# A change to a kernel

A Trainium2 kernel in raw Bass. Each change is traced through the code before it is run; then its result is given, and at the end why.

## The inputs

From the reference program:

~~~python
kernel_name = 'mk_xattn_seq_d4_seqx_r4_c09a52'
~~~

The reference program's inputs, by name, type and shape:

~~~text
x: float32 [8, 112, 256]
ctx_1024: float32 [8, 375, 256]
mask_Bx1xSxS2_ff0: float32 [8, 1, 112, 375]
L0_xattn_sa_ln_g: float32 [256]
L0_xattn_sa_ln_b: float32 [256]
L0_xattn_sa_in_w: float32 [768, 256]
L0_xattn_sa_in_b: float32 [768]
L0_xattn_sa_out_w: float32 [256, 256]
L0_xattn_sa_out_b: float32 [256]
L0_xattn_ca_q_ln_g: float32 [256]
L0_xattn_ca_q_ln_b: float32 [256]
L0_xattn_ca_kv_ln_g: float32 [256]
L0_xattn_ca_kv_ln_b: float32 [256]
L0_xattn_ca_in_w: float32 [768, 256]
L0_xattn_ca_in_b: float32 [768]
L0_xattn_ca_out_w: float32 [256, 256]
L0_xattn_ca_out_b: float32 [256]
L0_xattn_moe_ln_g: float32 [256]
L0_xattn_moe_ln_b: float32 [256]
L0_xattn_router_w: float32 [8, 256]
L0_xattn_router_b: float32 [8]
L0_xattn_e_fc1_w: float32 [8, 1024, 256]
L0_xattn_e_fc1_b: float32 [8, 1024]
L0_xattn_e_fc2_w: float32 [8, 256, 1024]
L0_xattn_e_fc2_b: float32 [8, 256]
L1_xattn_ln1a_g: float32 [256]
L1_xattn_ln1a_b: float32 [256]
L1_xattn_ln1b_g: float32 [256]
L1_xattn_ln1b_b: float32 [256]
L1_xattn_ln2a_g: float32 [256]
L1_xattn_ln2a_b: float32 [256]
L1_xattn_ln2b_g: float32 [256]
L1_xattn_ln2b_b: float32 [256]
L1_xattn_sa_qw: float32 [256, 256]
L1_xattn_sa_qb: float32 [256]
L1_xattn_sa_kw: float32 [256, 256]
L1_xattn_sa_kb: float32 [256]
L1_xattn_sa_vw: float32 [256, 256]
L1_xattn_sa_vb: float32 [256]
L1_xattn_sa_pw: float32 [256, 256]
L1_xattn_sa_pb: float32 [256]
L1_xattn_ca_qw: float32 [256, 256]
L1_xattn_ca_qb: float32 [256]
L1_xattn_ca_kw: float32 [256, 256]
L1_xattn_ca_kb: float32 [256]
L1_xattn_ca_vw: float32 [256, 256]
L1_xattn_ca_vb: float32 [256]
L1_xattn_ca_pw: float32 [256, 256]
L1_xattn_ca_pb: float32 [256]
L1_xattn_m1_w1: float32 [256, 1024]
L1_xattn_m1_b1: float32 [1024]
L1_xattn_m1_w2: float32 [1024, 256]
L1_xattn_m1_b2: float32 [256]
L1_xattn_m2_w1: float32 [256, 1024]
L1_xattn_m2_b1: float32 [1024]
L1_xattn_m2_w2: float32 [1024, 256]
L1_xattn_m2_b2: float32 [256]
L2_xattn_s1: float32 [256]
L2_xattn_wq_c: float32 [256, 16, 64]
L2_xattn_wk_c: float32 [256, 4, 64]
L2_xattn_wv_c: float32 [256, 4, 64]
L2_xattn_wo_c: float32 [1024, 256]
L2_xattn_s2: float32 [256]
L2_xattn_w1_1: float32 [256, 2048]
L2_xattn_w2_1: float32 [1024, 256]
L2_xattn_s3: float32 [256]
L2_xattn_wq_s: float32 [256, 16, 64]
L2_xattn_wk_s: float32 [256, 4, 64]
L2_xattn_wv_s: float32 [256, 4, 64]
L2_xattn_wo_s: float32 [1024, 256]
L2_xattn_s4: float32 [256]
L2_xattn_w1_2: float32 [256, 2048]
L2_xattn_w2_2: float32 [1024, 256]
L3_xattn_ln1_w: float32 [256]
L3_xattn_ln2_w: float32 [256]
L3_xattn_Wq: float32 [256, 1024]
L3_xattn_Wk: float32 [256, 256]
L3_xattn_Wv: float32 [256, 256]
L3_xattn_Wo: float32 [1024, 256]
L3_xattn_Wgate: float32 [256, 1024]
L3_xattn_Wup: float32 [256, 1024]
L3_xattn_Wdown: float32 [1024, 256]
~~~

## The kernel

This version passes the check below. Parts that the changes do not touch are left out, as marked.

~~~python
from contextlib import ExitStack
import numpy as np
import concourse.bass as bass
from concourse import mybir
F32 = mybir.dt.float32
I32 = mybir.dt.int32
F32R = mybir.dt.float32r
ALU = mybir.AluOpType
ACT = mybir.ActivationFunctionType
AX_X = mybir.AxisListType.X
P = 128
B, S, D = 8, 112, 256
# ... lines 13 to 85 left out
        self.nprobs = 8 if self.pairs and dh == 16 else 4
        self.out_at = D if self.out_bank == 6 else 0
        self.pieces = [x for s in sorted(self.plan) for x in self.plan[s]]
        self.bank_of = {x: i % len(self.w_banks) for i, x in enumerate(self.pieces)}
        self.early = [x for s in sorted(self.plan) if s < self.out_step for x in self.plan[s]]
    def bank_at(self, s):
        return (s % 3 if s < 14 else 2 * s - 28) if self.s_banks == 3 else s % self.s_banks
    def in_bank(self, bank, before=None):
        end = len(self.pieces) if before is None else self.pieces.index(before)
        return sum(self.bank_of[x] == bank for x in self.pieces[:end])
class Mlp:
    def __init__(self, name, kind, eps, act, out_bias=None, experts=1):
        self.name, self.kind, self.eps, self.act, self.out_bias, self.experts = name, kind, eps, act, out_bias, experts
BLOCKS = [
    Attn("L0_sa", 16, False, "ln", 1e-5, qkv_bias=True, out_bias=0, reads_ctx=True),
    Attn("L0_ca", 16, True, "ln", 1e-5, norm_ctx=True, qkv_bias=True, out_bias=1),
    Mlp("L0_moe", "ln", 1e-5, "gelu", experts=E),
    Attn("L1_sa", 16, False, "ln", 1e-6, mask="causal", qkv_bias=True, out_bias=2),
    Mlp("L1_m1", "ln", 1e-6, "gelu", out_bias=True),
    Attn("L1_ca", 16, True, "ln", 1e-6, qkv_bias=True, out_bias=3),
    Mlp("L1_m2", "ln", 1e-6, "gelu", out_bias=True),
    Attn("L2_ca", 64, True, "rms", 1e-6, qk="norm"),
    Mlp("L2_m1", "rms", 1e-6, "swiglu"),
    Attn("L2_sa", 64, False, "rms", 1e-6, qk="norm"),
    Mlp("L2_m2", "rms", 1e-6, "swiglu"),
    Attn("L3_ca", 64, True, "rms", 1e-6, norm_ctx=True, mask="input", qk="rope"),
    Mlp("L3_m", "rms", 1e-6, "silu"),
]
NROWS = 4
class Batch:
    def __init__(self, i, o):
        self.i, self.o = i, o
    def __add__(self, k):
        return Batch(self.i, self.o + k)
def parity(m):
    return (m if isinstance(m, int) else m.o) % 2
def pair(m):
    return m // 2 if isinstance(m, int) else m.i + m.o // 2
def starts():
    at = dict(ws=0, hs=0, spread=0, w=0, w0=0, w1=0, w2=0, w3=0, turn=0, pair=0, out=0, xn=0, cn=0, unit=0, masked=0, group=0, o=0, qk=0, ctx=0, mask=0, ff=0, silu=0, clip=0, xt=0, hh=0, wat=0, wml=0)
    rows = []
    for blk in BLOCKS:
        rows.append(dict(at))
        if isinstance(blk, Attn):
            at["w"] += B * len(blk.pieces)
            for w in range(4):
                at[f"w{w}"] += B * blk.in_bank(w)
            at["out"] += B
            at["xn"] += B
            at["cn"] += B * blk.norm_ctx
            at["unit"] += B * blk.units
            at["turn"] += B * blk.units * (not blk.keys_first)
            at["spread"] += B * 2 * (blk.dh == 16 and blk.cross)
            at["pair"] += B * 2 * blk.keys_first
            at["masked"] += B * blk.units * (blk.mask == "causal")
            at["group"] += B * H // HG // blk.wg
            at["o"] += B * blk.no
            at["qk"] += B * bool(blk.qk)
            at["ctx"] += B // 2 * (blk.cross and not blk.ahead or blk.reads_ctx)
            at["mask"] += B // 2 * (blk.mask == "input")
            at["wat"] += 1
        else:
            at["xn"] += B // 2
            at["out"] += B
            if blk.experts > 1:
                at["hh"] += 4
                continue
            at["ws"] += FC
            at["hs"] += B // 2
            at["ff"] += 2 * FC
            at["silu"] += 2 * FC * (blk.act == "silu")
            at["clip"] += 2 * FC * (blk.act == "swiglu")
            at["xt"] += 2
            at["hh"] += 4
            at["wml"] += 1
    rows.append(at)
    return rows
START = starts()
UNITS = [(f, h) for f in range(FC) for h in range(2)]
UNITS[1], UNITS[2] = UNITS[2], UNITS[1]
SOON = 3
def feeds(n):
    return n + 1 < len(BLOCKS) and isinstance(BLOCKS[n + 1], Mlp) and BLOCKS[n + 1].experts == 1
def columns():
    at, n = {}, 0
    def put(name, width):
        nonlocal n
        at[name] = n
        n += width
    for blk in BLOCKS:
        put(blk.name + "_g", DC)
        if blk.kind == "ln":
            put(blk.name + "_b", DC)
        if isinstance(blk, Attn):
            if blk.norm_ctx:
                put(blk.name + "_cg", DC)
                if blk.kind == "ln":
                    put(blk.name + "_cb", DC)
            if blk.qkv_bias:
                for x in "qkv":
                    put(blk.name + "_b" + x, DC)
        elif blk.act == "gelu" and blk.experts == 1:
            put(blk.name + "_b1", FC)
            put(blk.name + "_b2", DC)
    put("mask16", 8)
    put("mask16of64", 4)
    put("mask64", 2)
    put("ident", P)
    put("causal", S)
    put("cosq", 64)
    put("sinq", 64)
    put("cosk", KC * 64)
    put("sink", KC * 64)
    put("earlier", E * E)
    put("upper", S)
    put("ones", S)
    put("fulls", B * S // P)
    put("tiles", NT)
    put("rw", DC * E)
    return at, n
COL, NCOL = columns()
def attn_width(blk):
    return DC * blk.cq * P + 2 * DC * D + blk.cq * D
def mlp_width(blk):
    return DC * FF * (1 if blk.act == "gelu" else 2) + FC * D + (FC if blk.experts > 1 else 0)
def build(nc, x, ctx, mask, consts, rows, b2, rbias, rows_hbm, results_hbm, keys_hbm, values_hbm, attn_w, mlp_w, out):
    with ExitStack() as es:
        def sb(name, shape, dt=F32):
            return es.enter_context(nc.sbuf_tensor(name, shape, dt))
        def sem(name):
            return es.enter_context(nc.semaphore(name))
        X = sb("X", [S, B, D])
        cst = sb("cst", [P, NCOL])
        bias_rows = sb("bias_rows", [P, NROWS, D])
        rb_row = sb("rb_row", [P, B * E])
        craw = sb("craw", [KP, 2, KC, D])
        mask_sb = sb("mask_sb", [S, 2, T])
        xn = sb("xn", [S, D])
        qs = sb("qs", [P, DC, S])
        wat = sb("wat", [P, 5 * FF])
        wml = sb("wml", [P, 8 * FF + 2 * FC])
        vz = sb("vz", [P, 2, KC * H * 32])
        stat = sb("stat", [KP, KC * B, 6])
        ctx_mean, ctx_var = sb("ctx_mean", [KP, KC * B])[:, :], sb("ctx_var", [KP, KC * B])[:, :]
        ctx_rstd = {kind: sb("ctx_rstd_" + kind, [KP, KC * B])[:, :] for kind in ("ln", "rms")}
        var = sb("var", [P, 32])
        rstd = sb("rstd", [P, 32])
        newton = sb("newton", [P, 32])
        negmax = sb("negmax", [S, H])
        rowsum = sb("rowsum", [S, H])
        rinv = sb("rinv", [S, H])
        scratch = sb("scratch", [S, FF])
        xo = scratch[:, 2 * D:4 * D].rearrange("p (t d) -> p t d", t=2)
        sizes = dict(qz=2 * H * S, kT=2 * DC * T, pT=4 * KC * HG * S, probs=6 * 448, ms=2 * 448, oT=8 * S,
                     cn=KC * D, hT=DC * S, cT=DC * T, qt=FF, kt=KC * D, sq=FF)
        arena = sb("arena", [P, sum(sizes.values())])
        view, a0 = {}, 0
        for k, n in sizes.items():
            view[k] = arena[:, a0:a0 + n]
            a0 += n
        qz = view["qz"].rearrange("p (t h s) -> p t h s", t=2, h=H)
        kT = view["kT"].rearrange("p (t c k) -> p t c k", t=2, c=DC)
# ... lines 248 to 267 left out
        xT = in_arena(DC * B * S).rearrange("p (c n) -> p c n", c=DC)
# ... lines 269 to 284 left out
        before = in_arena(E * E, S).rearrange("p (i j) -> p i j", i=E)
# ... lines 286 to 309 left out
        ps = es.enter_context(nc.psum_tensor("ps", [P, 8, 512], F32))
# ... lines 311 to 315 left out
        ident = cs("ident", P)
# ... lines 317 to 325 left out
        out_full, out_done = sem("out_full"), sem("out_done")
# ... lines 327 to 369 left out
        last = None
# ... lines 371 to 472 left out
        def _(sp):
            def load_attn(n):
# ... lines 475 to 477 left out
                if i >= back:
                    sp.wait_ge(out_done, START[ATTN[i - back] + 1]["out"])
                sp.dma_start(wat[:, o:o + attn_width(blk)], attn_w[n]).then_inc(wat_loaded[i % 2], 16)
            def load_mlp(n):
                blk, half = BLOCKS[n], wml_half(n)
                i = MLPS.index(n)
                if i:
                    sp.wait_ge(out_done, START[MLPS[i - 1] + 1]["out"])
                sp.dma_start(wml[:, WH * half:WH * half + mlp_width(blk)], mlp_w[n]).then_inc(wml_loaded[half], 16)
            def load_context(n):
# ... lines 488 to 500 left out
                if PREV_CROSS.get(n) is not None:
                    sp.wait_ge(out_done, START[PREV_CROSS[n] + 1]["out"])
# ... lines 503 to 521 left out
            sp.dma_start(X[:, :, :], x.rearrange("b s d -> s b d")).then_inc(loaded, 16)
# ... lines 523 to 532 left out
            def load_tiles(n):
# ... lines 534 to 549 left out
                sp.wait_ge(out_done, START[n]["out"])
# ... lines 551 to 580 left out
            sp.wait_ge(out_done, START[-1]["out"])
            sp.dma_start(out.rearrange("b s d -> s b d"), X[:, :, :]).then_inc(stored, 16)
# ... lines 583 to 585 left out
        def _(pe):
            def attention(n):
# ... lines 588 to 591 left out
                def piece(m, name, outs_before):
# ... lines 593 to 596 left out
                    if outs_before is not None and blk.w_banks[blk.bank_of[name]] == blk.out_bank:
                        wait(pe, out_done, outs_before)
# ... lines 599 to 602 left out
                    if name == "XT":
                        pe.wait_ge(xn_ready, count(st["xn"], 1, m, 1))
                        for c in range(DC):
                            last = nc.tensor.transpose(ps[:, W_BANK, c * S:(c + 1) * S], xn[:, c * P:(c + 1) * P],
                                                       ident[0:S, 0:S])
                    elif name in ("CT0", "CT1"):
# ... lines 609 to 613 left out
                        for q in range(KC):
                            src = cn[0:KP, q] if blk.norm_ctx else craw[:, par, q]
                            last = nc.tensor.transpose(ps[:, W_BANK, q * KP:(q + 1) * KP], src[:, c * P:(c + 1) * P],
                                                       ident[0:KP, 0:KP])
# ... lines 618 to 642 left out
                    elif name in ("QT0", "QT1"):
# ... lines 644 to 646 left out
                        for r in range(4):
                            last = nc.tensor.transpose(ps[:, W_BANK, r * S:(r + 1) * S],
                                                       qt[0:S, (4 * i + r) * P:(4 * i + r + 1) * P], ident[0:S, 0:S])
                    elif name in ("KT0", "KT1"):
# ... lines 651 to 653 left out
                        for q in range(blk.kc):
                            last = nc.tensor.transpose(ps[:, W_BANK, q * blk.kp:(q + 1) * blk.kp],
                                                       kt[0:blk.kp, q, c * P:(c + 1) * P], ident[0:blk.kp, 0:blk.kp])
# ... lines 657 to 698 left out
                def turn(b, s):
# ... lines 700 to 702 left out
                    for i in range(blk.heads):
                        for q in range(blk.kc):
                            o = (i * blk.kc + q) * S
                            last = nc.tensor.transpose(ps[0:blk.kp, T_BANK + s % blk.t_banks, o:o + S],
                                                       buf[:, i * blk.nk + q * blk.kp:i * blk.nk + (q + 1) * blk.kp],
                                                       ident[0:S, 0:S])
                    last.then_inc(transposed, 1)
                def weigh(b, g):
# ... lines 711 to 717 left out
                    if g == blk.wg - 1:
                        wait(pe, o_done, count(st["o"], blk.no, b))
                        if blk.out_bank == O_BANK:
                            wait(pe, out_done, count(st["out"], 1, b))
# ... lines 722 to 756 left out
                for k, name in enumerate(blk.pieces):
                    if blk.w_banks[blk.bank_of[name]] < T_BANK and not waited:
                        wait(pe, out_done, st["out"])
                        waited = True
                    piece(0, name, None)
                if not waited:
                    wait(pe, out_done, st["out"])
# ... lines 764 to 779 left out
                        if not blk.keys_first and s == blk.out_step and b != 0:
                            project(b + -1, min(b + 1, B) if isinstance(b, int) else b + 1)
                        if more(b):
                            for name in blk.plan.get(s, []):
                                piece(b + 1, name, count(st["out"], 1, b) if name not in blk.early else None)
                batches(pe, body)
            def turn_tokens(n, b2_):
                pe.wait_ge(xn_ready, START[n]["xn"] + b2_ + 1)
                if b2_ >= SOON:
                    wait(pe, out_done, START[n]["out"])
                for c in range(DC):
                    for j in range(2):
                        last = nc.tensor.transpose(ps[:, token_bank(b2_), (c * 2 + j) * S:(c * 2 + j + 1) * S],
                                                   xnA[:, 2 * b2_ + j, c * P:(c + 1) * P], ident[0:S, 0:S])
                last.then_inc(h_full, 1)
            def feed_forward(n):
                blk, st = BLOCKS[n], START[n]
                mm = nc.tensor.matmul
                glu = blk.act != "gelu"
                def hidden(out, f, v, half):
                    whi, wlo = chunk_parts(f, 2 if glu else 1)
                    tokens = slice(half * HALF, (half + 1) * HALF)
                    for k2 in range(DC):
                        for i, (w, h) in enumerate(((wlo, 0), (whi, 0), (whi, 1))):
                            last = mm(out, w[:, k2, v], h_split_sb[:, h, k2, tokens], start=k2 == 0 and i == 0,
                                      stop=k2 == DC - 1 and i == 2)
                    return last
                def up(t):
                    f, half = UNITS[t]
                    unit = st["ff"] + t
                    if half == 0:
                        pe.wait_ge(w1_split, st["ws"] + f + 1)
                    if f == 0:
                        pe.wait_ge(h_split, st["hs"] + 2 * (half + 1))
                    if t == 1 and glu:
                        pe.wait_ge(h_done, st["hh"] + SOON)
                        if BLOCKS[n - 1].out_bank < T_BANK:
                            pe.wait_ge(out_done, st["out"])
                    if glu:
                        if t >= 2 and blk.act == "silu":
                            pe.wait_ge(f_read, st["silu"] + t - 1)
                        elif t >= 2:
                            pe.wait_ge(f_min, st["clip"] + t - 1)
                            pe.wait_ge(f_lin, st["clip"] + t - 1)
                        for v in range(2):
                            last = hidden(ps[:, 2 * (t % 2) + v, 0:HALF], f, v, half)
                    else:
                        if t >= 4:
                            pe.wait_ge(f_act, unit - 3)
                        last = hidden(ps[:, t % 4, 0:HALF], f, 0, half)
                    last.then_inc(f_full, 1)
                def down(t):
                    f, half = UNITS[t]
                    unit = st["ff"] + t
                    pe.wait_ge(g_split, unit + 1)
                    if half == 0:
                        pe.wait_ge(w2_split, st["ws"] + f + 1)
                    whi, wlo = down_parts(f)
                    for c in range(DC):
                        for i, (w, g) in enumerate(((wlo, 0), (whi, 0), (whi, 1))):
                            last = mm(ACC(c, half), w[:, c * P:(c + 1) * P], g_split_sb[:, t % 2, g],
                                      start=f == 0 and i == 0, stop=f == FC - 1 and i == 2)
                    last.then_inc(g_used, 1)
                for t in range(2 * FC + 2):
                    if t == 2:
                        for b2_ in range(SOON, B // 2):
                            turn_tokens(n, b2_)
                    if t < 2 * FC:
                        up(t)
                    if t >= 2:
                        down(t - 2)
                for b in range(B):
                    if b % 4 == 0:
                        half = b // 4
                        pe.wait_ge(xt_act, st["xt"] + half + 1)
                        pe.wait_ge(xt_dve, st["xt"] + half + 1)
                        if half == 0:
# ... lines 857 to 866 stand in the diff
                mm = nc.tensor.matmul
                for j, name in enumerate(AHEAD_NAMES):
                    k = NAHEAD * m + j
                    bank = AHEAD_BANKS[k % 3]
                    wait(pe, ahead_done, k - 2)
                    if name == "CT0":
                        pe.wait_ge(ahead_loaded[m % 2], 16 * (m // 2 + 1))
                    if name == "K0":
                        pe.wait_ge(ahead_done, NAHEAD * m + 2)
                    c = int(name[-1])
                    if name[0] == "C":
                        for q in range(KC):
                            last = nc.tensor.transpose(ps[:, bank, q * KP:(q + 1) * KP], craw[:, m % 2, q, c * P:(c + 1) * P], ident[0:KP, 0:KP])
                    elif name[0] == "K":
                        for k2 in range(DC):
                            last = mm(ps[:, bank, 0:T], wk[:, k2, c * P:(c + 1) * P], cT_ahead[:, k2], start=k2 == 0, stop=k2 == DC - 1)
                    else:
                        for i, q in enumerate([0, 1] if c == 0 else [2]):
                            for k2 in range(DC):
                                last = mm(ps[0:KP, bank, i * D:(i + 1) * D], cT_ahead[:, k2, q * KP:(q + 1) * KP], wv[:, k2],
                                          start=k2 == 0, stop=k2 == DC - 1)
                    last.then_inc(ahead_full, 1)
            def mixture(n):
                st = START[n]
                mm = nc.tensor.matmul
                for b2_ in range(B // 2):
                    pe.wait_ge(xn_ready, st["xn"] + b2_ + 1)
                    if b2_ == B // 2 - 1:
                        wait(pe, out_done, st["out"])
                    for c in range(DC):
                        for j in range(2):
                            last = nc.tensor.transpose(ps[:, T_BANK + b2_, (c * 2 + j) * S:(c * 2 + j + 1) * S],
                                                       xnA[:, 2 * b2_ + j, c * P:(c + 1) * P], ident[0:S, 0:S])
                    last.then_inc(h_full, 1)
                rw = cs("rw", DC * E).rearrange("p (k e) -> p k e", k=DC)
                for b in range(B):
                    if b % 2 == 0:
                        pe.wait_ge(h_done, st["hh"] + b // 2 + 1)
                    for k2 in range(DC):
                        last = mm(ps[0:S, 3, b * E:(b + 1) * E], hA[:, k2, b * S:(b + 1) * S], rw[:, k2],
                                  start=k2 == 0, stop=k2 == DC - 1)
                last.then_inc(gate_full, 1)
                pe.wait_ge(wat_loaded[START[AHEAD_AT]["wat"] % 2], 16 * (START[AHEAD_AT]["wat"] // 2 + 1))
                context_ahead(0)
                pe.wait_ge(flagged, 1)
                mm(ps[0:S, 2, 0:E], cs("upper", S, S), counts, start=True, stop=True)
                mm(ps[0:S, 1, 0:E], cs("ones", S, S), counts, start=True, stop=True).then_inc(placed, 1)
                for m in range(1, 4):
                    context_ahead(m)
                pe.wait_ge(gate_ready, 1)
                for b in range(B):
                    last = nc.tensor.transpose(ps[0:E, 4 + b // 4, (b % 4) * S:(b % 4 + 1) * S], gates[:, :, b], ident[0:S, 0:S])
                last.then_inc(gt_full, 1)
                def turn_tile(t):
                    pe.wait_ge(rows_in[t % 2], 16 * (t // 2 + 1))
                    if t >= 2:
                        pe.wait_ge(tile_kept, t - 1)
                    for c in range(DC):
                        last = nc.tensor.transpose(ps[:, 6 + t % 2, c * P:(c + 1) * P], tile_rows[:, t % 2, c * P:(c + 1) * P], ident)
                    last.then_inc(tile_turned, 1)
                def tile_hidden(t):
                    w1 = expert_weights(t)[0]
                    pe.wait_ge(w1_in[t % 2], 16 * (t // 2 + 1))
                    pe.wait_ge(tile_kept, t + 1)
                    for f in range(FC):
                        if t >= 2 and f % 4 == 0:
                            pe.wait_ge(tile_act, 2 * (t - 2) + f // 4 + 1)
                        for k2 in range(DC):
                            last = mm(ps[:, 2 * (t % 2) + f // 4, f % 4 * P:(f % 4 + 1) * P], w1[:, k2, f * P:(f + 1) * P],
                                      tile_hT[:, t % 2, k2], start=k2 == 0, stop=k2 == DC - 1)
                        if f % 4 == 3:
                            last.then_inc(tile_up, 1)
                def tile_results(t):
                    w2 = expert_weights(t)[2]
                    pe.wait_ge(w2_in[t % 2], 16 * (t // 2 + 1))
                    pe.wait_ge(tile_act, 2 * (t + 1))
                    if t >= 2:
# ... lines 944 to 981 left out
        def _(act):
# ... lines 983 to 1101 left out
            def feed_forward(n):
# ... lines 1103 to 1148 left out
                for half in range(2):
                    act.wait_ge(g_used, st["ff"] + 2 * FC - 1 + half)
                    dst = xT[:, 0, half * HALF:(half + 1) * HALF]
# ... lines 1152 to 1212 left out
        def _(dve):
# ... lines 1214 to 1255 left out
            def statistics(link, n, b0, b1):
                if n == len(BLOCKS):
                    return
                blk = BLOCKS[n]
                dve.wait_ge(taken, B * n + b1)
                for b in range(b0, b1):
                    last = v.bn_aggr(mv8[0:S, b], stat8[0:S, b])
                link(last)
                if blk.kind == "rms":
                    link(v.tensor_tensor(newton[0:S, b0:b1], mv8[0:S, b0:b1, 0], mv8[0:S, b0:b1, 0], ALU.mult))
                    link(v.scalar_tensor_tensor(var[0:S, b0:b1], mv8[0:S, b0:b1, 1], blk.eps, newton[0:S, b0:b1], ALU.add, ALU.add))
                else:
                    link(v.tensor_scalar(var[0:S, b0:b1], mv8[0:S, b0:b1, 1], blk.eps, None, ALU.add))
                rsqrt(link, rstd8, S, b1, b0)
            def normalise_tokens(n, p0, p1):
                blk = BLOCKS[n]
                for b in range(2 * p0, 2 * p1):
                    last = normalise(xnA[:, b], X[:, b], blk.kind, rstd8[:, b:b + 1], mv8[0:S, b, 0:1])
# ... lines 1274 to 1283 left out
            def attention(n):
# ... lines 1285 to 1288 left out
                def xs(m):
                    return X[:, m] if isinstance(m, int) else X[:, bass.ds(m.i * 2 + m.o, 1)].rearrange("p o d -> p (o d)")
# ... lines 1291 to 1357 left out
                                last = v.tensor_tensor(k4[:, q], k4[:, q], cos.broadcast_to([KP, 4, 64]), ALU.mult)
                        if name == "kr3":
                            v.tensor_tensor(kt[0:KP], kt[0:KP], sq[0:KP, 0:KC * D].rearrange("p (k d) -> p k d", d=D), ALU.add)\
                                .then_inc(kr_ready, 1)
                        else:
                            link(last)
                def maxima(b, s):
                    par, half = parity(b), pair(b)
                    dve.wait_ge(scored, count(st["unit"], units, b, s + 1))
                    src = ps[0:S, blk.bank_at(s), 0:blk.heads * nk].rearrange("p (h k) -> p h k", k=nk)
                    if blk.mask == "input":
                        if s == 0:
                            dve.wait_ge(mask_loaded[par], half * 16 + 16)
                        at = lagged(b, s, 2, units)
                        if at:
                            reciprocals(*at)
                        v.tensor_tensor_reduce(ms[0:S, s % 2, 0:nk], ps[0:S, blk.bank_at(s), 0:nk], mask_sb[:, par], -1.0, 3.4028234e38,
                                               ALU.add, ALU.min, negmax[:, s:s + 1]).then_inc(maxed, 1)
                        return
                    if blk.mask:
                        wait(dve, exped, count(st["unit"], units, b, s - 1))
                        add = cs("causal", S, S).unsqueeze(1).broadcast_to([S, HG, S])
                        dst = ms[0:S, s % 2, 0:blk.heads * nk].rearrange("p (h k) -> p h k", k=nk)
                        v.tensor_tensor(dst, src, add, ALU.add).then_inc(masked, 1)
                        dve.wait_ge(masked, count(st["masked"], units, b, s + 1))
                        src = dst
                    v.tensor_reduce(negmax[:, s * blk.heads:(s + 1) * blk.heads], src, AX_X, ALU.max, negate=True).then_inc(maxed, 1)
                def reciprocals(b, s):
                    dve.wait_ge(exped, count(st["unit"], units, b, s + 1))
                    us = slice(s * blk.heads, (s + 1) * blk.heads)
                    v.reciprocal(rinv[:, us], rowsum[:, us]).then_inc(recipd, 1)
                def copy_turned(b, s):
                    dve.wait_ge(transposed, count(st["turn"], units, b, s + 1))
                    g = s // gu
                    wait(dve, av_done, count(st["group"], 4 // blk.wg, b, g - 3 if blk.wg == 1 else g // 2 - 1))
                    T_ = ps[0:kp, T_BANK + s % blk.t_banks]
                    if blk.cross:
                        last = v.tensor_copy(pT[0:kp, place(blk, s) // gu % 4, :, place(blk, s) % HG], T_[:, 0:KC * S].rearrange("p (k s) -> p k s", s=S))
                    else:
                        last = v.tensor_copy(pT[0:kp, g % 4, 0], T_[:, 0:HG * S].rearrange("p (h s) -> p h s", s=S))
                    last.then_inc(turned, 1)
                def add_chunks(b, s):
                    g, q = group_of(blk, s)
                    if q == 0:
                        return
                    dve.wait_ge(exped, count(st["unit"], units, b, s + 1))
                    new = pT[0:kp, g, q].rearrange("p h s -> p (h s)")
                    if q == 1:
                        v.tensor_tensor(psums[0:kp, g], pT[0:kp, g, 0].rearrange("p h s -> p (h s)"), new, ALU.add)\
                            .then_inc(part_summed, 1)
                    else:
                        dve.wait_ge(part_summed, count(0, 4, b, g + 1))
                        v.tensor_tensor(psums[0:kp, g], psums[0:kp, g], new, ALU.add).then_inc(summed, 1)
                def divide(b, p):
                    dve.wait_ge(av_done, count(st["group"], 2, b, p + 1))
                    v.reciprocal(inverse, ps[:, L_BANK, 0:HG * S]).then_inc(inverted, 1)
                    dve.wait_ge(inverted, count(st["pair"], 2, b, p + 1))
                    v.tensor_tensor(oT[:, 4 * p:4 * p + 4], ps[:, O_BANK, 0:HG * S].rearrange("p (r s) -> p r s", s=S),
                                    inverse.rearrange("p (r s) -> p r s", s=S), ALU.mult).then_inc(o_done, 1)
                def update(b):
                    dve.wait_ge(out_full, count(st["out"], 1, b, 1))
                    W = ps[0:S, blk.out_bank, blk.out_at:blk.out_at + D]
                    if blk.out_bias is not None:
                        links[0](v.tensor_tensor(xo[:, 0], W, bias_rows[0:S, blk.out_bias], ALU.add))
                        v.tensor_tensor(xs(b), xo[:, 0], xs(b), ALU.add).then_inc(out_done, 1)
                    else:
                        v.tensor_tensor(xs(b), W, xs(b), ALU.add).then_inc(out_done, 1)
                def take_updated(b):
                    if n + 1 < len(BLOCKS):
                        dve.wait_ge(out_done, count(st["out"], 1, b, 1))
                        take(b, xs(b))
                start = chain[0]
                behind = n > 0 and isinstance(BLOCKS[n - 1], Mlp) and BLOCKS[n - 1].experts == 1
                link = Links(start)
                for s in range(units):
                    for name in blk.dve.get(s, []):
                        if name != "norm" or not behind:
                            extra(name, 0, link)
# ... lines 1436 to 1442 stand in the diff
                def body(b):
                    if b == 0:
                        link = Links(start + c0)
                    elif b == B:
                        link = Links(start + B * c0 + (B - 1) * cu + context.k + after[0])
                    else:
                        link = Links(count(start + c0 - cu, c0 + cu, b))
                    links[0] = link
                    if blk.reads_ctx and b == B - 1:
                        dve.wait_ge(ctx_read, B)
                        context_statistics(context)
                        link = links[0] = Links(context.base + context.k)
                    for s in steps(b, blk, blk.out_step + 1):
                        if s == 0 and more(b) and blk.keys_first:
                            extra("norm", b + 1, link)
                        if b != B and not blk.keys_first:
                            maxima(b, s)
                        at = lagged(b, s, 1, units)
                        if blk.mask == "input" and b == B and s < 2:
                            reciprocals(*lagged(b, s, 2, units))
                        elif at and not blk.keys_first:
                            if blk.mask != "input":
                                reciprocals(*at)
                        elif at and blk.kc > 1:
                            add_chunks(*at)
                        if b == B and feeds(n) and s == 0 and blk.keys_first:
                            dve.wait_ge(scored, START[n + 1]["unit"])
                            normalise_tokens(n + 1, 0, SOON)
                        at = lagged(b, s, lag, units)
                        if at and not blk.keys_first:
                            copy_turned(*at)
                        if b == B and feeds(n) and s == 0 and not blk.keys_first:
                            dve.wait_ge(scored, START[n + 1]["unit"])
                            normalise_tokens(n + 1, 0, SOON)
                        if s == blk.out_step and b == B and feeds(n):
                            soon = Links(links[0].base + links[0].k)
                            split_tokens(soon, n + 1, 0, SOON)
                            links[0] = link = Links(soon.base + soon.k)
                            after[0] += soon.k
                        if s == blk.out_step and b != 0:
                            update(b + -1)
                            if b == B - 1 or b == B:
                                take_updated(b + -1)
                                tail = Links(links[0].base + links[0].k)
                                statistics(tail, n + 1, 0 if b == B - 1 else B - 1, b)
                                after[0] += tail.k
                        if more(b):
                            for name in blk.dve.get(s, []):
                                if name != "norm" or not blk.keys_first:
                                    extra(name, b + 1, link)
                        if s == blk.out_step and more(b) and b != 0:
                            take_updated(b + -1)
                        if at and blk.keys_first and at[1] % (2 * gu) == 2 * gu - 1:
                            divide(at[0], at[1] // (2 * gu))
                    if b == B:
                        chain[0] = start + B * (c0 + cu) + context.k + after[0]
                batches(dve, body)
            def feed_forward(n):
                blk, st = BLOCKS[n], START[n]
                link = Links(chain[0])
                normalise_tokens(n, SOON, B // 2)
                split_tokens(link, n, SOON, B // 2)
                def split_hidden(t, unit):
                    if blk.act == "swiglu":
                        dve.wait_ge(g_rounded, st["clip"] + t + 1)
                    else:
                        if unit - st["ff"] >= 2:
                            dve.wait_ge(g_used, unit - 1)
                        link(v.tensor_copy(g_split_sb[:, t % 2, 0], g32[:, t % 2]))
                    v.tensor_tensor(g_split_sb[:, t % 2, 1], g32[:, t % 2], g_split_sb[:, t % 2, 0].bitcast(F32), ALU.subtract)\
                        .then_inc(g_split, 1)
                for t in range(2 * FC):
                    unit = st["ff"] + t
                    if blk.act == "gelu":
                        dve.wait_ge(f_act, unit + 1)
                    elif blk.act == "silu":
                        dve.wait_ge(f_act, unit + 1)
                        v.tensor_tensor(g32[:, t % 2], ps[:, 2 * (t % 2) + 1, 0:HALF], ta[:, t % 2], ALU.mult).then_inc(f_read, 1)
                        dve.wait_ge(f_read, st["silu"] + t + 1)
                    else:
                        dve.wait_ge(f_full, unit + 1)
                        v.tensor_scalar(ta[:, t % 2], ps[:, 2 * (t % 2), 0:HALF], 7.0, None, ALU.min).then_inc(f_min, 1)
                        dve.wait_ge(f_lin, st["clip"] + t + 1)
                        link(v.tensor_scalar(tc[:, t % 2], tc[:, t % 2], -6.0, 8.0, ALU.max, ALU.min))
                        link(v.tensor_tensor(tc[:, t % 2], tc[:, t % 2], ta[:, t % 2], ALU.mult))
                        if t:
                            split_hidden(t - 1, unit - 1)
                        dve.wait_ge(f_act, unit + 1)
                        v.tensor_tensor(g32[:, t % 2], tc[:, t % 2], tb[:, t % 2], ALU.mult).then_inc(g_made, 1)
                    if blk.act != "swiglu" or t == 2 * FC - 1:
                        split_hidden(t, unit)
                for half in range(2):
                    dve.wait_ge(g_used, st["ff"] + 2 * FC - 1 + half)
                    dst = xT[:, 1, half * HALF:(half + 1) * HALF]
                    if blk.out_bias:
                        last = v.tensor_scalar(dst, ACC(1, half), cs(blk.name + "_b2", DC)[:, 1:2], None, ALU.add)
                    else:
                        last = v.tensor_copy(dst, ACC(1, half))
# ... lines 1541 to 1552 stand in the diff
                blk, st = BLOCKS[n], START[n]
                link = Links(chain[0])
                for b in range(B):
                    last = normalise(xnA[:, b], X[:, b], blk.kind, rstd8[:, b:b + 1], mv8[0:S, b, 0:1])
                    if b % 2 == 1:
                        last.then_inc(xn_ready, 1)
                dve.wait_ge(gate_full, 1)
                link(v.tensor_tensor(logits, ps[0:S, 3, 0:B * E].rearrange("p (b e) -> p b e", b=B),
                                     rb_row[0:S].rearrange("p (b e) -> p b e", b=B), ALU.add))
                link(v.tensor_reduce(lmax, logits, AX_X, ALU.max))
                v.tensor_tensor(picked, logits, lmax.unsqueeze(2).broadcast_to([S, B, E]), ALU.subtract).then_inc(gate_exp, 1)
                for b in range(B):
                    lj = logits[:, b].unsqueeze(1).broadcast_to([S, E, E])
                    li = logits[:, b].unsqueeze(2).broadcast_to([S, E, E])
                    v.tensor_tensor(big1[:, b], lj, li, ALU.is_gt)
                    last = v.tensor_tensor(big2[:, b], lj, li, ALU.is_equal)
                link(last)
                early = cs("earlier", E * E, S).rearrange("p (i j) -> p i j", i=E)
                link(v.tensor_tensor(big2, big2, early.unsqueeze(1).broadcast_to([S, B, E, E]), ALU.mult))
                link(v.tensor_tensor(big1, big1, big2, ALU.add))
                link(v.tensor_reduce(rank, big1, AX_X, ALU.add))
                link(v.tensor_scalar(flags, rank, float(TOP), None, ALU.is_lt))
                by_expert = flags.rearrange("p b e -> p e b")
                v.tensor_reduce(counts, by_expert, AX_X, ALU.add).then_inc(flagged, 1)
                for b in range(B):
                    last = v.tensor_tensor(big1[:, b], by_expert, early[:, b].unsqueeze(1).broadcast_to([S, E, B]), ALU.mult)
                link(last)
                link(v.tensor_reduce(within, big1, AX_X, ALU.add))
                dve.wait_ge(gate_exp, 2)
                link(v.scalar_tensor_tensor(lexp, rank, float(TOP), lexp, ALU.is_lt, ALU.mult))
                link(v.tensor_reduce(gsum, lexp, AX_X, ALU.add))
                link(v.reciprocal(grec, gsum))
                dve.wait_ge(placed, 1)
                totals = ps[0:S, 1, 0:E].unsqueeze(2).broadcast_to([S, E, B * S // P])
                link(v.tensor_tensor(over, totals, cs("fulls", B * S // P, S).unsqueeze(1).broadcast_to([S, E, B * S // P]), ALU.is_gt))
                link(v.tensor_reduce(ntiles, over, AX_X, ALU.add))
                link(v.tensor_tensor(before, ntiles.unsqueeze(1).broadcast_to([S, E, E]), early, ALU.mult))
                link(v.tensor_reduce(tile0, before, AX_X, ALU.add))
                link(v.scalar_tensor_tensor(slots, tile0.unsqueeze(1).broadcast_to([S, B, E]), float(P),
                                            ps[0:S, 2, 0:E].unsqueeze(1).broadcast_to([S, B, E]), ALU.mult, ALU.add))
                link(v.tensor_tensor(slots, slots, within, ALU.add))
                for k in range(TOP):
                    link(v.scalar_tensor_tensor(picked, rank, float(k), slots, ALU.is_equal, ALU.mult))
                    link(v.tensor_reduce(slot32[:, k], picked, AX_X, ALU.add))
                    v.tensor_copy(slot[:, k], slot32[:, k]).then_inc(slot_ready, 1)
                link(v.tensor_tensor(until, tile0, ntiles, ALU.add))
                link(v.tensor_tensor(behind, until[0:1].unsqueeze(1).broadcast_to([1, NT, E]),
                                     cs("tiles", NT, 1).unsqueeze(2).broadcast_to([1, NT, E]), ALU.is_le))
                link(v.tensor_reduce(expert32, behind, AX_X, ALU.add))
                v.tensor_scalar(expert, expert32, float(E - 1), None, ALU.min).then_inc(experts_known, 1)
                by_token = gates[:, :, :].rearrange("p e b -> p b e")
                v.tensor_tensor(by_token, lexp, grec.unsqueeze(2).broadcast_to([S, B, E]), ALU.mult).then_inc(gate_ready, 1)
                dve.wait_ge(gate_ready, 1)
                for k in range(TOP):
                    link(v.scalar_tensor_tensor(picked, rank, float(k), by_token, ALU.is_equal, ALU.mult))
                    link(v.tensor_reduce(gate[:, k], picked, AX_X, ALU.add))
                def keep_tile(t):
                    dve.wait_ge(tile_turned, t + 1)
                    if t >= 2:
                        dve.wait_ge(tile_up, 2 * (t - 1))
                    for c in range(DC):
                        last = v.tensor_scalar(tile_hT[:, t % 2, c], ps[:, 6 + t % 2, c * P:(c + 1) * P], cs(blk.name + "_g", DC)[:, c:c + 1],
                                               cs(blk.name + "_b", DC)[:, c:c + 1], ALU.mult, ALU.add)
                    last.then_inc(tile_kept, 1)
                def add_bias(b, bank):
                    v.tensor_tensor(X[:, b], ps[0:S, bank, D:2 * D], X[:, b], ALU.add).then_inc(bias_added, 1)
                keep_tile(0)
                keep_tile(1)
                for t in range(NT):
                    if t + 2 < NT:
                        keep_tile(t + 2)
                    dve.wait_ge(tile_down, t + 1)
                    if t >= 2:
                        dve.wait_ge(tile_stored[t % 2], 16 * (t // 2))
                    v.tensor_copy(tile_out[:, t % 2], ps[:, 4 + t % 2, 0:D]).then_inc(tile_out_kept, 1)
                    if 2 <= t < 2 + B:
                        add_bias(t - 2, 4 + t % 2)
                dve.wait_ge(bias_added, B)
                for b in range(B):
                    dve.wait_ge(gathered[b], 16 * TOP)
                    link(v.scalar_tensor_tensor(X[:, b], results[:, b, 0], gate[:, 0, b:b + 1], X[:, b], ALU.mult, ALU.add))
                    v.scalar_tensor_tensor(X[:, b], results[:, b, 1], gate[:, 1, b:b + 1], X[:, b], ALU.mult, ALU.add).then_inc(out_done, 1)
                    dve.wait_ge(out_done, st["out"] + b + 1)
                    take(b, X[:, b])
                    if b == B - 2:
                        statistics(link, n + 1, 0, B - 1)
                statistics(link, n + 1, B - 1, B)
# ... lines 1640 to 1644 left out
            for b in range(B):
                take(b, X[:, b])
            first = Links(chain[0])
            statistics(first, 0, 0, B)
            chain[0] += first.k
            for n, blk in enumerate(BLOCKS):
                wait(dve, out_done, START[n]["out"])
# ... lines 1652 to 1752 left out
def kernel(**inputs):
# ... lines 1754 to 1783 left out
    put("ident", np.eye(P, dtype=np.float32))
# ... lines 1785 to 1793 left out
    put("earlier", np.tile((np.arange(E)[None] < np.arange(E)[:, None]).astype(np.float32).reshape(1, -1), (P, 1)))
# ... lines 1795 to 1838 left out
~~~

## The check

Each version is built for the chip and then run in the instruction-level simulator with its race detector on. The run must end, and the outputs must be finite and agree with the reference within bounds. A version can fail by a data race, a semaphore race, a deadlock, NaN or inf, wrong values, a read of memory that it has not written, or a refusal by the build. The simulator fills memory that was never written with NaN and refuses most reads of bytes that still belong to an earlier tile.

## Change 1, to the kernel above

~~~diff
--- before.py
+++ after.py
@@ -857,10 +857,9 @@
                             pe.wait_ge(f_act, st["ff"] + 2 * FC)
                             if blk.act == "silu":
                                 pe.wait_ge(f_read, st["silu"] + 2 * FC)
-                        else:
-                            pe.wait_ge(out_done, st["out"] + 4)
+                    o = b % 2 * D
                     for c in range(DC):
-                        last = nc.tensor.transpose(ps[0:S, b % 4, c * P:(c + 1) * P], xT[:, c, b * S:(b + 1) * S], ident)
+                        last = nc.tensor.transpose(ps[0:S, b // 2, o + c * P:o + (c + 1) * P], xT[:, c, b * S:(b + 1) * S], ident)
                     last.then_inc(out_full, 1)
             def context_ahead(m):
                 _, wk, wv, _ = attn_weights(AHEAD_AT)
@@ -1436,7 +1435,7 @@
                 c0 = link.k
                 if behind:
                     late = Links(start + c0)
-                    statistics(late, n, B // 2, B)
+                    statistics(late, n, 1, B)
                     start += late.k
                 cu = int(blk.out_bias is not None)
                 context = Links(start + B * c0 + (B - 2) * cu)
@@ -1541,12 +1540,12 @@
                     last.then_inc(xt_dve, 1)
                 for b in range(B):
                     dve.wait_ge(out_full, st["out"] + b + 1)
-                    v.tensor_tensor(X[:, b], ps[0:S, b % 4, 0:D], X[:, b], ALU.add).then_inc(out_done, 1)
+                    v.tensor_tensor(X[:, b], ps[0:S, b // 2, b % 2 * D:(b % 2 + 1) * D], X[:, b], ALU.add).then_inc(out_done, 1)
                     if n + 1 < len(BLOCKS):
                         dve.wait_ge(out_done, st["out"] + b + 1)
                         take(b, X[:, b])
-                    if b == B // 2 - 1 and n + 1 < len(BLOCKS):
-                        statistics(link, n + 1, 0, B // 2)
+                    if b == 0 and n + 1 < len(BLOCKS):
+                        statistics(link, n + 1, 0, 1)
                         normalise(xn[:, :], X[:, 0], BLOCKS[n + 1].kind, rstd8[:, 0:1], mv8[0:S, 0, 0:1]).then_inc(xn_ready, 1)
                 chain[0] += link.k
             def mixture(n):
~~~

### Trace

**Step 1. Hunks.**
- Hunk 1 (PE, end of `feed_forward`): drops `pe.wait_ge(out_done, st["out"] + 4)` at b=4. The target of the output transposes moves from `ps[0:S, b % 4, c * P:...]` to `ps[0:S, b // 2, o + c * P:...]` with `o = b % 2 * D`.
- Hunk 2 (DVE, `attention`): the late statistics cover batches 1..7 instead of 4..7. Touches `stat8`, `mv8`, `var`, `newton`, `rstd8`, semaphore `taken`, and the link chain.
- Hunk 3 (DVE, end of `feed_forward`): the residual add reads bank `b // 2`, columns `b % 2 * D` to `(b % 2 + 1) * D`. Statistics for batch 0 alone, and the `xn` normalise with its `xn_ready` increment, move from b=3 to b=0.

**Step 2. Places and shapes.** With D=256, P=128 and DC=2, the PE writes as follows:
- b=0: bank 0, columns 0..255
- b=1: bank 0, columns 256..511
- b=2: bank 1, columns 0..255
- b=4: bank 2, columns 0..255
- b=7: bank 3, columns 256..511

The largest end is 512 fp32, exactly one 2 KiB bank, so each transpose stays inside one bank. Output is [112, 128] from `xT[:, c, b*S:(b+1)*S]`, a [128, 112] slice, as before. The DVE reads the same bank and columns for each b, so the indices on the two sides agree. The add has one PSUM input and one SBUF input, which is legal.

**Step 3. Is the dropped wait still needed for reuse?** Before, b=4 reused bank 0, which held batch 0, and the wait to `st["out"] + 4` protected it. Now b=4 goes to bank 2, columns 0..255, and none of the eight batches shares columns with another. No earlier output is overwritten. Against the hidden units that used banks 0..3, the half-0 waits on `f_act` (and `f_read` for silu) stand before b=0. For swiglu, `g_split` of every unit was waited on by `down`, and that follows the `f_min` and `f_lin` chain of the unit. The next block's pieces on low banks still do `wait(pe, out_done, st["out"])`, with the next block's start, which is all eight adds. The bytes are therefore safe without the wait.

**Step 4. Do the accumulate bits matter when two batches share a bank?** On trn2, a first write clears bits for the whole bank over the written quadrants, not the data. Each transpose stands alone and nothing accumulates onto batch 0 when batch 1 arrives. The values survive.

**Step 5. What orders PE and DVE inside one bank?** At b=0 the PE issues two transposes into bank 0, columns 0..255, and the second carries `last.then_inc(out_full, 1)`. At b=1, `b % 4 == 0` is false, so no wait of any kind stands before the next two transposes into bank 0, columns 256..511.

On the DVE, `dve.wait_ge(out_full, st["out"] + b + 1)` with b=0 passes on that first increment. Then `v.tensor_tensor(X[:, b], ps[0:S, b // 2, ...], X[:, b], ALU.add)` reads bank 0, columns 0..255, partitions 0..111. The PE is writing partitions 0..111 of bank 0 for b=1 at that time. All four quadrants are shared.

Could something order them? The PE would have to wait on `out_done >= st["out"] + 1`, and no such line is printed in the loop. The DVE would have to wait for `out_full` at `st["out"] + 2` before reading batch 0, but its threshold is `st["out"] + 1`. Neither order is enforced.

**Step 6. Does disjointness of columns excuse it?** The Trainium skill's PSUM page says that a TensorE write and a VectorE read in one bank and quadrant at once raise `PSUM_COLLISION`, disjoint columns included, and that the guard must be by bank and quadrant. So the pair b=0 read / b=1 write is an unordered bank conflict.

**Step 7. Middle and last trips.** For b=2 and 3 the pair repeats in bank 1, for b=4 and 5 in bank 2, and for b=6 and 7 in bank 3. At b=4 the PE waits for `xt_act` and `xt_dve`, which guard `xT`. Between b=4 and b=5 there is again nothing. At b=7 the PE writes bank 3 while the DVE may be adding batch 6. Under the old `b % 4` layout, b=0..3 each had a bank of their own, and the second half waited for all four adds, so no such pair existed. The printed expert code keeps the same bank discipline: `tile_hidden` signals `tile_up` only at `f % 4 == 3`, when a whole bank is filled.

**Step 8. Statistics at b=0.** `take(0, ...)` follows the wait on `out_done`. `statistics(link, n + 1, 0, 1)` waits `taken` at `B * (n + 1) + 1`, which needs only batch 0 taken. The body of `take` is left out, but its place before this wait is the same as for the old threshold `+ 4` at b=3, so no deadlock appears. The number of `link` calls printed in `statistics` depends on the kind and not on the width, so `link.k` and `late.k` keep their values. The body of `rsqrt` is left out.

**Step 9. Late statistics.** `statistics(late, n, 1, B)` waits `taken` at `B * n + 8` and writes columns 1..7. Column 0 was written by hunk 3, so all eight are covered once. It runs before `body`, where batch 1 is first normalised. Every non-expert Mlp in `BLOCKS` is followed by an attention or by the end, so `behind` is true wherever the batch-0 shortcut was taken. This closes with `if behind:`.

**Step 10. The earlier write of `xn`.** Its last readers are XT transposes of the previous attention, whose batches all reached `out_done` before this block. The new `xn_ready` increment can only be consumed by the PE after its own output loop, since the PE issues the XT piece later in its queue. The counts are unchanged: one increment per block here.

**Step 11. Weighing.** The data flow, counts and coverage are consistent, and values would come out right if only bytes mattered. The fault left is that of steps 5 to 7: PE transposes for an odd batch go into the same bank and quadrants that the DVE is reading for the even batch, with no semaphore between them. It occurs in every non-expert Mlp, first in `L1_m1`. The forecast is a race report for a PSUM bank conflict. The doubt is whether the detector works by bank or by bytes.

Verdict before the run: it fails with a data race (chance of passing: 27 in 100).

### Result

The version failed with a data race.

~~~text
PsumBankConflict: PSUM bank conflict (core 0): DVE READ(ps) and the earlier PE WRITE(ps) both use PSUM bank 0, partitions 0-31, and nothing orders them: the earlier instruction is PE instruction #3016 and engine DVE is only synchronized with PE instructions through #3014.
Prior Instruction I-3758 :  PE Matmult out=[dt.float32@ps_set+384:[[4096, 112], [1, 128]]] in=[dt.float32@cst_set+104:[[1188, 128], [1, 128]], dt.float32@arena_set+5744:[[19498, 128], [1, 112]]] start_tensor_calc=True stop_tensor_calc=True is_transpose=True tile_size=(128, 128) tile_position=(0, 0)  update:S[out_full]++1
Current Instruction I-13284 : DVE TensorTensor wait:S[out_full]>=33 out=[dt.float32@X_set:[[2048, 112], [1, 256]]] in=[dt.float32@ps_set:[[4096, 112], [1, 256]], dt.float32@X_set:[[2048, 112], [1, 256]]] op=AluOpType.add  update:S[out_done]++1
~~~

## Trying a fix

Step 5 found this: PE #3016, at `ps_set+384`, is batch 1's second transpose; the DVE add waits only for `out_full` 33, batch 0 of `L1_m1`, reached at #3014. The add must wait for its pair's second increment; the packed layout and early statistics stay.

~~~diff
--- before.py
+++ after.py
@@ -1540,5 +1540,5 @@
                     last.then_inc(xt_dve, 1)
                 for b in range(B):
-                    dve.wait_ge(out_full, st["out"] + b + 1)
+                    dve.wait_ge(out_full, st["out"] + b // 2 * 2 + 2)
                     v.tensor_tensor(X[:, b], ps[0:S, b // 2, b % 2 * D:(b % 2 + 1) * D], X[:, b], ALU.add).then_inc(out_done, 1)
                     if n + 1 < len(BLOCKS):
~~~

The thresholds become 2, 2, 4, 4, 6, 6, 8, 8 above the block's start, so both batches of a bank are written before either is read, and later PE output goes to other banks. The PE loop waits for no add, so no cycle arises; the total stays eight. The risk is a fault hidden so far in the earlier `xn` write or in the one-column statistics, whose helpers `take` and `rsqrt` are left out. It looks small. Chance of passing: 88 in 100.

The patched version passed the check.

The run confirms that the pair wait orders both writes of a bank before either read, and that the early statistics pass with it; the patched version was not run on a chip. The patch cures the fault. It gives up overlap: the add of an even batch, batch 0 included, now also waits for the odd batch's transposes. A PE wait on `out_done` before each odd batch would be another place to mend.

## Why change 1 failed

The deciding rule is in the Trainium skill's PSUM page: accesses by two engines to one bank and quadrant must be ordered, and disjoint columns do not help. The passing kernel was protected by `b % 4`, one bank per batch in each half, and by `pe.wait_ge(out_done, st["out"] + 4)` before reuse.

By that page a chip would be harmed when the accesses overlap, which is likely here: `PSUM_COLLISION` is raised and the read mostly returns wrong data.

The trace in hindsight. Steps 5 and 6 decided it, and step 7 extends them to banks 1, 2 and 3 correctly. The result settles the closing doubt of step 11: the detector works by bank and partitions, since the columns named are disjoint. Step 8 left the body of `rsqrt` open, and the body of `take` is left out as well; the stop in `L1_m1` settled nothing about the moved statistics. The patched version keeps them and passes, so no second fault showed in this check.

To carry over. When PSUM results are packed so that two share a bank and a quadrant, check for each pair that the write of the second is ordered against another engine's read of the first, in one direction or the other, even where their columns are disjoint. A removed reuse wait must be judged by bank and quadrant as well as by bytes.
